# A change to a kernel

A Trainium2 kernel in raw Bass. Each change is traced through the code before it is run; then its result is given, and at the end why.

## The inputs

The reference program's inputs, by name, type and shape:

~~~text
x: float32 [8, 256, 256]
ctx_1024: float32 [8, 256, 256]
L0_attn_Wqkv: float32 [768, 256]
L0_attn_bqkv: float32 [768]
L0_attn_Wo: float32 [256, 256]
L0_attn_bo: float32 [256]
L0_xattn_Wq: float32 [256, 256]
L0_xattn_bq: float32 [256]
L0_xattn_Wk: float32 [256, 256]
L0_xattn_bk: float32 [256]
L0_xattn_Wv: float32 [256, 256]
L0_xattn_bv: float32 [256]
L0_xattn_gamma: float32 [256]
L0_xattn_beta: float32 [256]
L0_ffn_w_router: float32 [256, 8]
L0_ffn_wi: float32 [8, 256, 1024]
L0_ffn_wo: float32 [8, 1024, 256]
~~~

## The kernel

This version passes the check below. Parts that the changes do not touch are left out, as marked.

~~~python
from contextlib import ExitStack
import concourse.bass as bass
from concourse import mybir
F32 = mybir.dt.float32
BF16 = mybir.dt.bfloat16
U32 = mybir.dt.uint32
ALU = mybir.AluOpType
ACT = mybir.ActivationFunctionType
AX = mybir.AxisListType.X
P = 128
B, T, D = 8, 256, 256
H, HD, WIN = 16, 16, 64
C = D // P
HC = H // C
QT = T // P
NT = B * QT
G = H // 4
Q_SLOTS = (0, 1, 0, 1, 2, 0)
K_SLOTS = (0, 0, 1, 1, 0, 2)
SIDE = len(Q_SLOTS) * 16
KR = 6 * HD
MR = 3
KEYS0 = {"s": 192, "c": 256}
JOBS = 3 * G
E, TOPK, CAP, F = 8, 2, 160, 1024
GROUPS = 2
GB = B // GROUPS
GT = NT // GROUPS
FC = F // P
REST = CAP - P
ZW = 2 * D // 8
NG = E * TOPK * GT
ROW = D + 4
TOKENS = NT * P
NO_TOKEN = 1e9
ID, GATE, ID4 = D, D + 1, D + 2
BAD = 4096.0
NEG = -3.0e38
EPS = 1e-5
UNITS = [("s", 0), ("s", 1), ("s", 2), ("s", 3), ("c", 0), ("s", 4), ("c", 1), ("s", 5), ("c", 2), ("s", 6), ("c", 3), ("s", 7),
         ("c", 4), ("c", 5), ("c", 6), ("c", 7)]
UNIT_OF = {u: k for k, u in enumerate(UNITS)}
PAIRS = 4
TOK = 3
X1S = 4
WSLOTS = 4
XES = 5
X_SLOT = (0, 1, 2, 3, 0, 1, 2, 0)
X_TURN = (1, 1, 1, 1, 2, 2, 2, 3)
X_BEFORE = {4: 0, 5: 1, 6: 2, 7: 4}
LOADS = ((-20, 0), (-17.3, 1), (-16, 2), (-5, 3), (-4, 4), (2, 5), (6, 6), (14, 7), (22, 8), (26, 9))
PASSES = [(e, 0) for e in range(E)] + [(e, 1) for e in reversed(range(E))]
def first_slot(k):
    return JOBS * k + (2 if k >= 4 else 0)
def in_order():
    plan = []
    def add(slot, name, k, n=0):
        plan.append((slot, len(plan), name, k, n))
    for k, (layer, b) in enumerate(UNITS):
        n0 = first_slot(k)
        if layer == "s":
            for later, earlier in X_BEFORE.items():
                if earlier == b:
                    add(n0 + 9.6, "LX", UNIT_OF["s", later])
            if b == 3:
                add(n0 + 9.7, "LC", UNIT_OF["c", 2])
            for at, name in ((-19, "QS"), (-18, "SQ"), (-17.5, "KS"), (-16.5, "SK"), (8.5, "VS"), (20, "XB"),
                             (34, "Y2"), (35, "WO"), (36, "R3"), (36.8, "L3")):
                add(n0 + at, name, k)
        else:
            if b + TOK < B:
                add(n0 + 11.1, "LC", UNIT_OF["c", b + TOK])
            late = 2 if b == B - 1 else 0
            for at, name in ((-19, "KC"), (-18, "CK"), (late - 11.5, "XC"), (late - 10.2, "QC"), (late - 9.2, "SC"), (late - 6, "XA"), (10, "VC"),
                             (33.3, "FQ"), (34.4, "R1"), (35.2, "L1"), (37, "R2"), (37.7, "L2")):
                add(n0 + at, name, k)
            for at, name in ((38.4, "XS"), (38.5, "XR"), (40, "RT")) if b == B - 1 else ((39.4, "XS"), (39.5, "XR"), (40.9, "RT")):
                add(n0 + at, name, k)
        for j in range(JOBS):
            add(n0 + j, "N", k, j)
            add(n0 + 18 + j, "T", k, j)
        add(n0 + 12, "MP", k)
        add(n0 + 14, "MT", k)
        for g in range(G):
            add(n0 + 22.2 + 3 * g, "PV", k, g)
        add(n0 + 32.6, "YA", k)
        add(n0 + 32.9, "YB", k)
    for at, i in LOADS:
        add(at, "LD", i)
    for n in range(GROUPS):
        end = first_slot(UNIT_OF[("c", (n + 1) * GB - 1)]) + 41
        for at, name in ((0, "GA"), (1, "GP"), (2, "GC"), (3, "GD")):
            add(end + at, name, n)
        for i in range(TOPK * GT):
            add(end + 3.1 + 0.75 * i, "GS", n, i)
    begin = [195, 203, 210]
    while len(begin) < len(PASSES) + 1:
        begin.append(begin[-1] + 5.4)
    for x, t in enumerate(begin):
        if x < len(PASSES):
            add(t, "H0", x)
            add(t + 2, "H1", x)
            add(t + 3.2, "H2", x)
            add(184.5 + x if x < 2 else begin[x - 2] + 1.9, "EL", x)
            add(begin[0] - 1 if x == 0 else begin[x - 1] + 4, "XT", x)
        if x > 0:
            add(t + 0.8, "EY", x - 1)
            add(t + 1.5, "ES", x - 1)
    for i in range(WSLOTS):
        add(first_slot(12 + i) + 30.5, "WL", i)
        add(begin[i + 1] + 1, "WL", i + WSLOTS)
        add(begin[E + i + 1] + 1, "WL", E + i)
    for c in range(GB):
        add(begin[E] + 4.2 + 0.1 * c, "FL", 0, c)
        for at, name in ((2.6, "FM"), (2.8, "FR"), (4.5, "FF"), (4.6, "FN"), (4.9, "FS")):
            add(begin[E + 1 + c] + at, name, 0, c)
        add(begin[-1] + 1.6 + 0.01 * c, "FL", 1, c)
        for at, name in ((0, "FM"), (0.1, "FR"), (1.3, "FF"), (1.4, "FN"), (1.5, "FS")):
            add(begin[-1] + 2 + c + at, name, 1, c)
    return [seg[2:] for seg in sorted(plan)]
PLAN = in_order()
WORK_SEGS = ("QS", "KS", "VS", "KC", "XC", "QC", "VC", "FQ", "XR", "RT", "MT", "YA", "YB", "Y2", "WO", "GP", "XT", "H0", "H1", "H2", "EY")
WB = 3
WORK_TURN = {seg[0:2]: (i % WB, i // WB) for i, seg in enumerate(seg for seg in PLAN if seg[0] in WORK_SEGS)}
def weights_of(i):
    e = i if i < E else 2 * WSLOTS + 3 - i
    return e, e % WSLOTS
def weight_turn(e, n):
    return 1 if e < WSLOTS and n == 0 else 2 if e >= WSLOTS else 3
def attention_and_experts(nc: bass.Bass, a, out):
    with ExitStack() as ctx:
        def sb(name, shape, dt=F32):
            return ctx.enter_context(nc.sbuf_tensor(name, shape, dt))
        def sem(name):
            return ctx.enter_context(nc.semaphore(name))
        def sems(name, n):
            return [sem(f"{name}{i}") for i in range(n)]
        work = [ctx.enter_context(nc.psum_tensor(f"work{i}", [P, 512], F32)) for i in range(WB)]
        nat = [ctx.enter_context(nc.psum_tensor(f"nat{i}", [P, 512], F32)) for i in range(2)]
        byk = [ctx.enter_context(nc.psum_tensor(f"byk{i}", [P, 512], F32)) for i in range(2)]
        pv = ctx.enter_context(nc.psum_tensor("pv", [P, 512], F32))
        ident = sb("ident", [P, P])
        identb = sb("identb", [P, P], BF16)
        causal_q = sb("causal_q", [P, 1, P], BF16)
        window_q = sb("window_q", [P, 1, P], BF16)
        window_q1 = sb("window_q1", [P, 1, 192], BF16)
        causal_k = sb("causal_k", [P, 1, P], BF16)
        window_k0 = sb("window_k0", [P, 1, 192], BF16)
        window_k1 = sb("window_k1", [P, 1, P], BF16)
        mq0 = {"s": window_q, "c": causal_q}
        mq1 = {"s": window_q1, "c": causal_q}
        mk0 = {"s": window_k0, "c": causal_k}
        mk1 = {"s": window_k1, "c": causal_k}
# ... lines 154 to 170 left out
        PAIR_U = H * T
# ... lines 172 to 210 left out
        before = sb("before", [P, NG])
        pos = sb("pos", [P, GROUPS, TOPK * GT])
        slot = sb("slot", [P, GROUPS, TOPK * GT])
        late = sb("late", [P, GROUPS, TOPK * GT])
# ... lines 215 to 218 left out
        def flat(tile, names):
            return tile[tuple([slice(None)] * len(tile.shape))].rearrange(f"p {names} -> p ({names})")
# ... lines 221 to 235 left out
        x_dram = nc.dram_tensor("expert_x", [E * GROUPS * CAP, ROW], F32).ap()
        y_dram = nc.dram_tensor("token_y", [TOKENS + P + P // 4, D], F32).ap()
# ... lines 238 to 265 left out
        def wait(eng, semaphore, value):
            if value > 0:
                eng.wait_ge(semaphore, value)
        def computed(eng, name, k):
            b, n = WORK_TURN[name, k]
            eng.wait_ge(work_full[b], n + 1)
            return work[b]
        def emptied(eng, name, k):
            b, n = WORK_TURN[name, k]
            eng.wait_ge(work_free[b], n + 1)
        def released(name, k):
            return work_free[WORK_TURN[name, k][0]]
        def last_t(eng, k):
            eng.wait_ge(byk_full[(JOBS - 1) % 2], (JOBS * k + JOBS - 1) // 2 + 1)
        def walk(handlers):
            for name, k, n in PLAN:
                f = handlers.get(name)
                if f is not None:
                    layer, b = UNITS[k]
                    f(k, n, layer, b)
        def x_T(b):
            return xT[:, X_SLOT[b], :, :] if X_SLOT[b] < TOK else cT[:, TOK - 1, :, :]
        block = ctx.enter_context(nc.Block())
        @block.sync
        def _(sp):
# ... lines 291 to 293 left out
            def LX(k, n, layer, b):
                computed(sp, "VS", UNIT_OF["s", X_BEFORE[b]])
                sp.dma_start(x_T(b), a["x_T"][b]).then_inc(x_in[X_SLOT[b]], 16)
            def LC(k, n, layer, b):
                if b == 2:
                    computed(sp, "VS", UNIT_OF["s", 3])
                else:
                    computed(sp, "VC", UNIT_OF["c", b - TOK])
                sp.dma_start(cT[:, b % TOK, :, :], a["ctx_T"][b]).then_inc(c_in[b % TOK], 16)
            def stack_side(side, k):
                if k >= PAIRS:
                    last_t(sp, k - PAIRS)
                sp.wait_ge(split[side], k + 1)
                for i, part in enumerate(Q_SLOTS if side == "q" else K_SLOTS):
                    sp.dma_start(stack[side, k % PAIRS][i * HD:(i + 1) * HD, :, :], parts[side][:, k % 2, part, :, :])\
                        .then_inc(stacked[side][k % PAIRS], 16)
            def side_q(k, n, layer, b):
                stack_side("q", k)
            def side_k(k, n, layer, b):
                stack_side("k", k)
                if k < PAIRS:
                    if k == 0:
                        sp.wait_ge(pool_cols, 1)
                    sp.dma_start(stack["k", k][KR:KR + MR, :, :].rearrange("p h t -> p (h t)").rearrange("p (a b) -> p a b", b=P),
                                 onesb[0:MR, :].unsqueeze(1).broadcast_to([MR, H * T // P, P])).then_inc(ones_in[k], 16)
            def MT(k, n, layer, b):
                emptied(sp, "MT", k)
                for i in range(MR):
                    sp.dma_start(stack["q", k % PAIRS][KR + i:KR + i + 1, :, :], mT[i * H:(i + 1) * H, k % 2, :])\
                        .then_inc(m_rows[k % 2], 16)
            def EL(x, _, layer, b):
                e, n = PASSES[x]
                row = (e * GROUPS + n) * CAP
                if x == 0:
                    sp.wait_ge(pv_full, G * UNIT_OF["s", B - 1] + G)
                if x % E == 0:
                    for k in range(TOPK):
                        for half in range(2):
                            sp.wait_ge(put_done[k][half], GT // 2 * 16 * (n + 1))
                if x == 3:
                    for k in (14, 15):
# ... lines 335 to 342 left out
            y_v = y_dram[0:TOKENS, :].rearrange("(t p) d -> p t d", p=P)
            def XS(k, n, layer, b):
                sp.wait_ge(x2_ready, b + 1)
                sp.dma_start(y_v[:, b * QT:(b + 1) * QT, :], xres[:, b * QT:(b + 1) * QT, 0:D]).then_inc(x2_stored, 16)
            def FL(n, c, layer, _):
                b = n * GB + c
                if c == 0:
                    for i in range(2):
                        sp.wait_ge(y_stored[i], 32 * (E // 2) * (n + 1))
                sp.dma_start(xres[:, b * QT:(b + 1) * QT, 0:D], y_v[:, b * QT:(b + 1) * QT, :]).then_inc(got_in[c], 16)
            def FS(n, c, layer, _):
                b = n * GB + c
                sp.wait_ge(out_ready, b + 1)
                sp.dma_start(out_v[:, b * QT:(b + 1) * QT, :], xres[:, b * QT:(b + 1) * QT, 0:D]).then_inc(out_stored, 16)
# ... lines 357 to 359 left out
        def _(pe):
            def work_job(name, k, emit):
                b, n = WORK_TURN[name, k]
                wait(pe, work_free[b], n)
                emit(work[b]).then_inc(work_full[b], 1)
            def transposes(bank, srcs):
                for i, src in enumerate(srcs):
                    last = nc.tensor.transpose(bank[:, i * P:(i + 1) * P], src, ident[:, :])
                return last
            def by_feature(bank, w, m0, tokens):
                for m in range(C):
                    for c in range(C):
                        last = nc.tensor.matmul(bank[:, m * T:(m + 1) * T], w[:, c, m0 + m * P:m0 + (m + 1) * P], tokens[:, c, :],
                                                start=(c == 0), stop=(c == C - 1))
                return last
            def by_token(bank, w, n0, tokens):
                for t in range(QT):
                    for c in range(C):
                        last = nc.tensor.matmul(bank[:, t * D:(t + 1) * D], tokens[:, c, t * P:(t + 1) * P], w[:, c, n0:n0 + D],
                                                start=(c == 0), stop=(c == C - 1))
                return last
            def QS(k, n, layer, b):
                if b == 0:
                    pe.wait_ge(ws_in, 16)
                pe.wait_ge(x_in[X_SLOT[b]], 16 * X_TURN[b])
                work_job("QS", k, lambda bank: by_feature(bank, ws, 0, x_T(b)))
            def KS(k, n, layer, b):
                work_job("KS", k, lambda bank: by_feature(bank, ws, D, x_T(b)))
            def VS(k, n, layer, b):
                if b == 0:
                    pe.wait_ge(w_s_v_in, 16)
                work_job("VS", k, lambda bank: by_token(bank, ws, 2 * D, x_T(b)))
            def KC(k, n, layer, b):
                if b == 0:
                    pe.wait_ge(wc_in["k"], 16)
                pe.wait_ge(c_in[b % TOK], 16 * (b // TOK + 1))
                work_job("KC", k, lambda bank: by_feature(bank, wc["k"], 0, cT[:, b % TOK, :, :]))
            def VC(k, n, layer, b):
                if b == 0:
                    pe.wait_ge(wc_in["v"], 16)
                work_job("VC", k, lambda bank: by_token(bank, wc["v"], 0, cT[:, b % TOK, :, :]))
            def XC(k, n, layer, b):
                pe.wait_ge(x1_ready, b + 1)
                work_job("XC", k, lambda bank: transposes(
                    bank, [x1[:, b % X1S, t, c * P:(c + 1) * P] for c in range(C) for t in range(QT)]))
            def QC(k, n, layer, b):
                if b == 0:
                    pe.wait_ge(wc_in["q"], 16)
                emptied(pe, "XC", k)
                work_job("QC", k, lambda bank: by_feature(bank, wc["q"], 0, x1_T))
            def bank_scores(bank, mask, heads, w, at, emit_pair):
                mw = mask.shape[2]
                nc.tensor.matmul(bank[:, 0:heads * w].rearrange("p (h t) -> p h t", t=w)[:, :, at:at + mw], identb[:, :],
                                 mask[:, :, :].broadcast_to([P, heads, mw]), start=True, stop=False, skip_group_check=True)
                for i in range(heads):
                    lhsT, rhs = emit_pair(i)
                    last = nc.tensor.matmul(bank[:, i * w:(i + 1) * w], lhsT, rhs, start=False, stop=(i == heads - 1), skip_group_check=True)
                return last
            def N(k, j, layer, b):
# ... lines 419 to 431 left out
                else:
                    h0, w = 4 * g + 2 * (i - 1), KEYS0[layer]
                    last = bank_scores(bank, mq1[layer], 2, w, w - mq1[layer].shape[2],
                                       lambda h: (q[0:KR, h0 + h, P:T], ks[0:KR, h0 + h, T - w:T]))
                last.then_inc(nat_full[job % 2], 1)
            def MT(k, n, layer, b):
                pe.wait_ge(mp_ready, k + 1)
                def emit(bank):
                    o = bank[:, :].bitcast(BF16)
                    for t in range(QT):
                        last = nc.tensor.transpose(o[:, t * P:(t + 1) * P], mp[:, k % 2, t, :], identb[:, :])
                    return last
                work_job("MT", k, emit)
# ... lines 445 to 478 left out
            def Y1(name, t):
                def handle(k, n, layer, b):
                    pe.wait_ge(yT_ready, 2 * (k + 1))
                    work_job(name, k, lambda bank: transposes(bank, [yT[:, g, t * P:(t + 1) * P] for g in range(G)]))
                return handle
            def FQ(k, n, layer, b):
                work_job("FQ", k, lambda bank: transposes(
                    bank, [fq[:, b % X1S, c, t * P:(t + 1) * P] for t in range(QT) for c in range(C)]))
            def Y2(k, n, layer, b):
                pe.wait_ge(ynat_ready, b + 1)
                work_job("Y2", k, lambda bank: transposes(
                    bank, [ynat["s"][:, t, c * P:(c + 1) * P] for c in range(C) for t in range(QT)]))
            def WO(k, n, layer, b):
                if b == 0:
                    pe.wait_ge(w_s_o_in, 16)
                emptied(pe, "Y2", k)
                work_job("WO", k, lambda bank: by_token(bank, woT, 0, yn_T))
            def XR(k, n, layer, b):
                pe.wait_ge(x2_ready, b + 1)
                work_job("XR", k, lambda bank: transposes(
                    bank, [xres[:, b * QT + t, c * P:(c + 1) * P] for c in range(C) for t in range(QT)]))
            def RT(k, n, layer, b):
                if b == 0:
                    pe.wait_ge(wr_in, 16)
                emptied(pe, "XR", k)
                def emit(bank):
                    for t in range(QT):
                        for c in range(C):
                            last = nc.tensor.matmul(bank[:, t * 8:(t + 1) * 8], x2_T[:, c, t * P:(t + 1) * P], wr[:, c, :],
                                                    start=(c == 0), stop=(c == C - 1))
                    return last
                work_job("RT", k, emit)
            def GP(n, _, layer, b):
                pe.wait_ge(pool_consts, 1)
                pe.wait_ge(choice_ready, n + 1)
                def emit(bank):
                    nc.tensor.matmul(bank[:, 0:NG], tri[:, :], choice[:, n, :], start=True, stop=True)
                    return nc.tensor.matmul(bank[:, NG:2 * NG], onesb[:, :], choice[:, n, :], start=False, stop=True, skip_group_check=True)
                work_job("GP", n, emit)
            def XT(x, _, layer, b):
                pe.wait_ge(xe_in[x % XES], 32 * (x // XES + 1))
                def emit(bank):
                    for c in range(C):
                        for t, rows_of in ((0, P), (1, REST)):
                            mm = nc.tensor.transpose(bank[:, c * CAP + t * P:c * CAP + t * P + rows_of],
                                                     xe[x % XES][0:rows_of, t, c * P:(c + 1) * P], ident[0:rows_of, 0:rows_of])
                    return mm
                work_job("XT", x, emit)
# ... lines 527 to 532 left out
                    def emit(bank):
                        for i, f in enumerate(features):
                            for c in range(C):
                                mm = nc.tensor.matmul(bank[:, i * CAP:(i + 1) * CAP], wi[e % WSLOTS][:, c, f * P:(f + 1) * P],
                                                      xeT[x % 2][:, c, :], start=(c == 0), stop=(c == C - 1))
                        return mm
                    work_job(name, x, emit)
                return handle
            def EY(x, _, layer, b):
                e, n = PASSES[x]
                pe.wait_ge(wo_in[e % WSLOTS], 16 * weight_turn(e, n))
                for name in ("H0", "H1", "H2"):
                    emptied(pe, name, x)
                def emit(bank):
                    for f in range(FC):
                        nc.tensor.matmul(bank[:, 0:D], hT[x % 2][:, f, 0:P], wo[e % WSLOTS][:, f, :], start=(f == 0), stop=(f == FC - 1))
                    for f in range(FC):
                        for j in range(4):
                            mm = nc.tensor.matmul(bank[32 * j:32 * j + REST, D:D + ZW], hT[x % 2][:, f, P:CAP],
                                                  wo[e % WSLOTS][:, f, j * ZW:(j + 1) * ZW], start=(f == 0), stop=(f == FC - 1),
                                                  skip_group_check=True)
                    return mm
                work_job("EY", x, emit)
# ... lines 556 to 560 left out
        def _(act):
            nc.scalar.preload_act_table_set("natural_log_exp_and_others")
            def two(bank):
                return bank[:, :].rearrange("p (a b) -> p a b", a=2)
            def biased(dst, name, k, first, func):
                bank = computed(act, name, k)
                for m in range(C):
                    last = nc.scalar.activation(dst[:, m, :], bank[:, m * T:(m + 1) * T], func, bias=bias[:, first + m:first + m + 1])
                return last
            def parts_free(side, k):
                if k >= 2:
                    act.wait_ge(stacked[side][(k - 2) % PAIRS], SIDE * ((k - 2) // PAIRS + 1))
            def QS(k, n, layer, b):
                if b == 0:
                    act.wait_ge(bias_in, 16)
                parts_free("q", k)
                biased(parts["q"][:, k % 2, 0, :, :], "QS", k, 0, ACT.Identity).then_inc(part0["q"], 1)
            def KS(k, n, layer, b):
                parts_free("k", k)
                biased(parts["k"][:, k % 2, 0, :, :], "KS", k, C, ACT.Identity).then_inc(part0["k"], 1)
            def QC(k, n, layer, b):
                if b >= X1S:
                    computed(act, "FQ", UNIT_OF["c", b - X1S])
                elif b == 1:
                    act.wait_ge(cleared, 16)
                parts_free("q", k)
                biased(parts["q"][:, k % 2, 0, :, :], "QC", k, 2 * C, ACT.Relu).then_inc(part0["q"], 1)
                biased(fq[:, b % X1S, :, :], "QC", k, 2 * C, ACT.Relu).then_inc(released("QC", k), 1)
            def KC(k, n, layer, b):
                parts_free("k", k)
                if b > 0:
                    act.wait_ge(split["k"], UNIT_OF["c", b - 1] + 1)
                biased(parts["k"][:, k % 2, 0, :, :], "KC", k, 3 * C, ACT.Relu).then_inc(part0["k"], 1)
                biased(fk[:, :, :], "KC", k, 3 * C, ACT.Relu).then_inc(released("KC", k), 1)
            def copy_out(name, dst, prior=None):
                def handle(k, n, layer, b):
                    bank = computed(act, name, k)
                    if prior is not None and b > 0:
                        computed(act, prior, UNIT_OF[layer, b - 1])
                    nc.scalar.activation(dst[:, :, :], two(bank), ACT.Copy).then_inc(released(name, k), 1)
                return handle
            def MT(k, n, layer, b):
                bank = computed(act, "MT", k)
                wait(act, m_rows[k % 2], 16 * MR * (k // 2))
                nc.scalar.activation(mT[:, k % 2, :], bank[0:MR * H, :].bitcast(BF16)[:, 0:T], ACT.Copy).then_inc(released("MT", k), 1)
            def T_(k, j, layer, b):
                job = JOBS * k + j
# ... lines 608 to 617 left out
                nc.scalar.activation(dst, src, ACT.Exp, scale=0.25).then_inc(exp_ready, 1)
            def PV(k, g, layer, b):
                if g % 2 == 0:
                    return
                if g == 1 and k > 0:
                    computed(act, "YA", k - 1)
                    computed(act, "YB", k - 1)
                act.wait_ge(pv_full, G * k + g + 1)
                nc.scalar.activation(yT[:, g - 1:g + 1, :], two(pv), ACT.Copy).then_inc(yT_ready, 1)
            def rstd_of(norm, number, y, variance, log):
                if norm == "s" and number == 0:
                    act.wait_ge(eps_ready, 1)
                act.wait_ge(var_ready[norm], number + 1)
                nc.scalar.activation(log, variance, ACT.Ln, bias=eps[:, :]).then_inc(lnv_ready[norm], 1)
                act.wait_ge(lnv_ready[norm], number + 1)
                nc.scalar.activation(y, log, ACT.Exp, scale=-0.5).then_inc(rstd_ready[norm], 1)
            def R1(k, n, layer, b):
                rstd_of("c", 2 * b, rstd["c"][:, :], mv["c"][:, :, 1], lnv["c"][:, :])
            def R2(k, n, layer, b):
                rstd_of("c", 2 * b + 1, rstd["c"][:, :], mv["c"][:, :, 1], lnv["c"][:, :])
            def R3(k, n, layer, b):
                rstd_of("s", b, rstd["s"][:, :], mv["s"][:, :, 1], lnv["s"][:, :])
            def GC(n, _, layer, b):
                act.wait_ge(diff_ready, n + 1)
                nc.scalar.activation(expd[:, n * GT:(n + 1) * GT, :], diff[:, n * GT:(n + 1) * GT, :], ACT.Exp).then_inc(expd_ready, 1)
            def LD(i, n, layer, b):
                if i == 0:
# ... lines 645 to 664 left out
                else:
                    nc.scalar.dma_start(wr[:, :, :], a["w_router"]).then_inc(wr_in, 16)
            def WL(i, n, layer, b):
                if i < WSLOTS:
                    last_t(act, 12 + i)
                else:
                    computed(act, "EY", i - WSLOTS if i < E else i)
                e, slot_of = weights_of(i)
                nc.scalar.dma_start(wi[slot_of], a["ffn_wi"][e]).then_inc(wi_in[slot_of], 16)
                nc.scalar.dma_start(wo[slot_of], a["ffn_wo"][e]).then_inc(wo_in[slot_of], 16)
            def clear(k, n, layer, b):
                if b == 0:
                    act.wait_ge(zeros_ready, 1)
                    nc.scalar.dma_start(x_dram.rearrange("(p n a) d -> p n (a d)", p=P, a=4),
                                        no_rows.unsqueeze(1).broadcast_to([P, E * GROUPS * CAP // P // 4, 4 * ROW])).then_inc(cleared, 16)
            def XT(x, _, layer, b):
                bank = computed(act, "XT", x)
                if x >= 2:
                    computed(act, "H2", x - 2)
                nc.scalar.activation(xeT[x % 2][:, :, :], bank[:, 0:C * CAP].rearrange("p (c t) -> p c t", c=C), ACT.Copy)\
                    .then_inc(released("XT", x), 1)
            def hidden(name, features):
                def handle(x, _, layer, b):
                    bank = computed(act, name, x)
                    if x >= 2:
                        computed(act, "EY", x - 2)
                    n = len(features)
                    nc.scalar.activation(hT[x % 2][:, features[0]:features[-1] + 1, :],
                                         bank[:, 0:n * CAP].rearrange("p (f t) -> p f t", f=n), ACT.Relu).then_inc(released(name, x), 1)
                return handle
            def FR(n, c, layer, _):
                b = n * GB + c
                t = slice(b * QT, (b + 1) * QT)
                rstd_of("out", b, last_rstd[:, t], last_mv[:, t, 1], last_log[:, t])
            def FN(n, c, layer, _):
                b = n * GB + c
                act.wait_ge(shift_ready, b + 1)
                for t in range(b * QT, (b + 1) * QT):
                    last = nc.scalar.activation(xres[:, t, 0:D], xres[:, t, 0:D], ACT.Identity, bias=last_shift[:, t:t + 1],
                                                scale=last_rstd[:, t:t + 1])
                last.then_inc(out_ready, 1)
            walk({"QS": QS, "KS": KS, "KC": KC, "QC": QC, "XC": copy_out("XC", x1_T), "Y2": copy_out("Y2", yn_T, "WO"),
                  "XR": copy_out("XR", x2_T, "RT"), "MT": MT, "T": T_, "PV": PV, "R1": R1, "R2": R2, "R3": R3, "GC": GC, "XB": clear, "LD": LD, "WL": WL,
                  "XT": XT, "H0": hidden("H0", range(0, 3)), "H2": hidden("H2", range(6, 8)), "FR": FR, "FN": FN})
        @block.vector
        def _(dve):
            V = nc.vector
            seq = [0]
            def link(ins):
                seq[0] += 1
                ins.then_inc(dve_seq, 1)
                dve.wait_ge(dve_seq, seq[0])
# ... lines 717 to 732 left out
            def SQ(k, n, layer, b):
                split_psum("q", "QS", k, b, 0, resq)
            def SK(k, n, layer, b):
                split_psum("k", "KS", k, b, C, res_sk)
            def LD(i, n, layer, b):
                if i in (2, 3):
                    link(V.memset(vone["sc"[i - 2]][:, :, :, :, :], 1.0))
            def SC(k, n, layer, b):
                dve.wait_ge(part0["q"], k + 1)
                emptied(dve, "QC", k)
                wait(dve, split["q"], k)
                p = [parts["q"][:, k % 2, i, :, :] for i in range(3)]
                link(V.tensor_tensor(resq[:, :, :], fq[:, b % X1S, :, :], p[0], ALU.subtract))
                link(V.tensor_copy(p[1], resq[:, :, :]))
                V.tensor_tensor(p[2], resq[:, :, :], p[1], ALU.subtract).then_inc(split["q"], 1)
            def v_out(name, k, layer, b):
                if b == 0:
                    dve.wait_ge(rows_in, 16)
                if b >= 2:
                    dve.wait_ge(pv_full, G * UNIT_OF[layer, b - 2] + G)
                bank = computed(dve, name, k)
                return V.tensor_tensor(vone[layer][:, b % 2, :, :, 0:HD], bank[:, :].rearrange("p (t h d) -> p t h d", t=QT, h=H),
                                       bv[layer].unsqueeze(1).broadcast_to([P, QT, D]).rearrange("p t (h d) -> p t h d", h=H), ALU.add)
            def VS(k, n, layer, b):
                v_out("VS", k, layer, b).then_inc(released("VS", k), 1)
            def VC(k, n, layer, b):
                v_out("VC", k, layer, b).then_inc(released("VC", k), 1)
            def N(k, j, layer, b):
                job = JOBS * k + j
                g, i = divmod(j, 3)
                bank = nat[job % 2]
                dve.wait_ge(nat_full[job % 2], job // 2 + 1)
                if i == 0:
                    dst, src = negm[:, k % 2, 0, 4 * g:4 * g + 4], bank[:, :].rearrange("p (h k) -> p h k", h=4)
                else:
                    w = KEYS0[layer]
                    dst = negm[:, k % 2, 1, 4 * g + 2 * i - 2:4 * g + 2 * i]
                    src = bank[:, 0:2 * w].rearrange("p (h k) -> p h k", h=2)
                V.tensor_reduce(dst, src, AX, ALU.max, negate=True).then_inc(nat_free[job % 2], 1)
            def MP(k, n, layer, b):
                for i in range(2):
                    dve.wait_ge(nat_free[i], JOBS // 2 * (k + 1))
                if k >= 2:
                    computed(dve, "MT", k - 2)
                m, p = negm[:, k % 2, :, :], [mp[:, k % 2, :, i * H:(i + 1) * H] for i in range(3)]
                link(V.tensor_copy(p[0], m))
                link(V.tensor_tensor(rm[:, :, :], m, p[0], ALU.subtract))
                link(V.tensor_copy(p[1], rm[:, :, :]))
                V.tensor_tensor(p[2], rm[:, :, :], p[1], ALU.subtract).then_inc(mp_ready, 1)
            def moments(layer):
                for t in range(QT):
                    i = V.bn_stats(stats[layer][:, t, :], r[layer][:, t, :])
                link(i)
                for t in range(QT):
                    i = V.bn_aggr(mv[layer][:, t, :], stats[layer][:, t, :])
                i.then_inc(var_ready[layer], 1)
            def newton_step(y, variance, tmp):
                link(V.tensor_tensor(tmp, y, y, ALU.mult))
                link(V.scalar_tensor_tensor(out=tmp, in0=variance, scalar=EPS, in1=tmp, op0=ALU.add, op1=ALU.mult))
                link(V.tensor_scalar(tmp, tmp, -0.5, 1.5, ALU.mult, ALU.add))
                link(V.tensor_tensor(y, y, tmp, ALU.mult))
            def refine(layer, number):
                dve.wait_ge(rstd_ready[layer], number + 1)
                newton_step(rstd[layer][:, :], mv[layer][:, :, 1], newton[:, :])
            def Y1(name, t):
                def handle(k, n, layer, b):
                    bank = computed(dve, name, k)
                    if layer == "s" and b > 0:
                        computed(dve, "Y2", UNIT_OF["s", b - 1])
                    y = bank[:, :].rearrange("p (h d) -> p h d", h=H)
                    link(V.reciprocal(rec[:, t, :], y[:, :, HD]))
                    i = V.tensor_tensor(ynat[layer][:, t, :].rearrange("p (h d) -> p h d", h=H), y[:, :, 0:HD],
                                        rec[:, t, :].unsqueeze(2).broadcast_to([P, H, HD]), ALU.mult)
                    i.then_inc(released(name, k), 1)
                    if layer == "s" and t == QT - 1:
                        emptied(dve, "YA", k)
                        emptied(dve, "YB", k)
                        V.sem_inc(ynat_ready, 1)
                return handle
            def FQ(k, n, layer, b):
                bank = computed(dve, "FQ", k)
                for name in ("YA", "YB"):
                    emptied(dve, name, k)
                for t in range(QT):
# ... lines 817 to 819 left out
                    i = V.tensor_tensor(o, q, y, ALU.add)
                i.then_inc(released("FQ", k), 1)
                emptied(dve, "FQ", k)
                moments("c")
# ... lines 824 to 829 left out
                link(i)
            def L1(k, n, layer, b):
                refine("c", 2 * b)
                dve.wait_ge(x1b_ready, b + 1)
                for t in range(QT):
                    i = V.scalar_tensor_tensor(out=r["c"][:, t, :], in0=r["c"][:, t, :], scalar=rstd["c"][:, t:t + 1],
                                               in1=x1[:, b % X1S, t, :], op0=ALU.mult, op1=ALU.add)
                link(i)
                moments("c")
            def scaled(layer, dst_of):
                for t in range(QT):
                    i = V.tensor_scalar(dst_of(t), r[layer][:, t, :], mv[layer][:, t, 0:1], rstd[layer][:, t:t + 1],
                                        ALU.subtract, ALU.mult)
                return i
            def L2(k, n, layer, b):
                refine("c", 2 * b + 1)
                scaled("c", lambda t: xres[:, b * QT + t, 0:D]).then_inc(x2_ready, 1)
            def WO(k, n, layer, b):
                bank = computed(dve, "WO", k)
                dve.wait_ge(xb_ready, b + 1)
                V.tensor_tensor(r["s"][:, :, :], bank[:, :].rearrange("p (t d) -> p t d", t=QT), xres[:, b * QT:(b + 1) * QT, 0:D],
                                ALU.add).then_inc(released("WO", k), 1)
                emptied(dve, "WO", k)
                moments("s")
            def L3(k, n, layer, b):
                refine("s", b)
                scaled("s", lambda t: x1[:, b % X1S, t, :]).then_inc(x1_ready, 1)
            def RT(k, n, layer, b):
                bank = computed(dve, "RT", k)
                V.tensor_copy(logits[:, b * QT:(b + 1) * QT, :], bank[:, 0:QT * 8].rearrange("p (t e) -> p t e", t=QT))\
                    .then_inc(released("RT", k), 1)
            def GA(n, _, layer, b):
                emptied(dve, "RT", UNIT_OF["c", (n + 1) * GB - 1])
                tiles = slice(n * GT, (n + 1) * GT)
# ... lines 864 to 866 left out
                V.tensor_tensor(diff[:, tiles, :], top[:, tiles, :], top[:, tiles, 0:1].broadcast_to([P, GT, 8]), ALU.subtract)\
                    .then_inc(diff_ready, 1)
                for t in range(n * GT, (n + 1) * GT):
                    i = V.max_index(topi[:, t, :], top[:, t, :], logits[:, t, :])
                link(i)
                link(V.tensor_copy(idxf[:, tiles, :], topi[:, tiles, 0:TOPK]))
                dve.wait_ge(pool_consts, 1)
                by_choice = choice[:, n, :].rearrange("p (e k t) -> p t e k", e=E, k=TOPK)
                for k in range(TOPK):
                    i = V.tensor_tensor(by_choice[:, :, :, k], iota_e[:, :].unsqueeze(1).broadcast_to([P, GT, E]),
                                        idxf[:, tiles, k].unsqueeze(2).broadcast_to([P, GT, E]), ALU.is_equal)
                i.then_inc(choice_ready, 1)
                for k in range(TOPK):
                    i = V.scalar_tensor_tensor(out=slot[:, n, k * GT:(k + 1) * GT], in0=idxf[:, tiles, k],
                                               scalar=float(GROUPS * CAP), in1=gbase[:, n, k * GT:(k + 1) * GT], op0=ALU.mult, op1=ALU.add)
            def GC(n, _, layer, b):
                bank = computed(dve, "GP", n)
                upto, sums = bank[:, 0:NG], bank[:, NG:2 * NG]
                link(V.tensor_tensor_scan(before[:, :], goes_on[:, :], sums, 0.0, ALU.mult, ALU.add))
                link(V.tensor_tensor(before[:, :], before[:, :], sums, ALU.subtract))
                i = V.tensor_tensor(before[:, :], before[:, :], upto, ALU.add)
                i.then_inc(released("GP", n), 1)
                emptied(dve, "GP", n)
                link(V.tensor_tensor(before[:, :], before[:, :], choice[:, n, :], ALU.mult))
                link(V.tensor_reduce(pos[:, n, :], before[:, :].rearrange("p (e kt) -> p kt e", e=E), AX, ALU.add))
                V.tensor_scalar(late[:, n, :], pos[:, n, :], float(CAP), BAD, ALU.is_gt, ALU.mult)
                link(V.tensor_tensor(slot[:, n, :], slot[:, n, :], pos[:, n, :], ALU.add))
                link(V.tensor_tensor(slot[:, n, :], slot[:, n, :], late[:, n, :], ALU.add))
                V.tensor_copy(put[:, n * TOPK * GT:(n + 1) * TOPK * GT], slot[:, n, :]).then_inc(routed, 1)
            def GD(n, _, layer, b):
                tiles = slice(n * GT, (n + 1) * GT)
                dve.wait_ge(expd_ready, n + 1)
                link(V.tensor_reduce(esum[:, tiles], expd[:, tiles, :], AX, ALU.add))
                link(V.reciprocal(esum[:, tiles], esum[:, tiles]))
                V.tensor_tensor(gates[:, tiles, :], expd[:, tiles, 0:TOPK], esum[:, tiles].unsqueeze(2).broadcast_to([P, GT, TOPK]), ALU.mult)\
                    .then_inc(gates_ready, 1)
            def H1(x, _, layer, b):
                bank = computed(dve, "H1", x)
                if x >= 2:
                    computed(dve, "EY", x - 2)
                V.tensor_scalar(hT[x % 2][:, 3:6, :], bank[:, 0:3 * CAP].rearrange("p (f t) -> p f t", f=3), 0.0, None, ALU.max)\
                    .then_inc(released("H1", x), 1)
            def EY(x, _, layer, b):
                bank = computed(dve, "EY", x)
                if x >= 2:
                    dve.wait_ge(y_stored[x % 2], 32 * (x // 2))
                x_e = xe[x % XES]
                if x == 0:
                    dve.wait_ge(pool_cols, 1)
                V.tensor_scalar(target[:, x % 2, 0:1], x_e[:, 0, ID:ID + 1], spare[:, 0:1], None, ALU.min)
                V.tensor_scalar(target[:, x % 2, 1:2], x_e[:, 1, ID4:ID4 + 1], quarter[:, :], spare[:, 1:2], ALU.add, ALU.min).then_inc(targets, 1)
                V.tensor_scalar(ye[x % 2][:, 1, 0:ZW], bank[:, D:D + ZW], x_e[:, 1, GATE:GATE + 1], None, ALU.mult)
                V.tensor_scalar(ye[x % 2][:, 0, :], bank[:, 0:D], x_e[:, 0, GATE:GATE + 1], None, ALU.mult).then_inc(released("EY", x), 1)
            def FM(n, c, layer, _):
                b = n * GB + c
                dve.wait_ge(got_in[c], 16 * (n + 1))
                tiles = range(b * QT, (b + 1) * QT)
                for t in tiles:
                    i = V.bn_stats(last_stats[:, t, :], xres[:, t, 0:D])
                link(i)
                for t in tiles:
                    i = V.bn_aggr(last_mv[:, t, :], last_stats[:, t, :])
                i.then_inc(var_ready["out"], 1)
            def FF(n, c, layer, _):
                b = n * GB + c
                dve.wait_ge(rstd_ready["out"], b + 1)
                tiles = slice(b * QT, (b + 1) * QT)
                newton_step(last_rstd[:, tiles], last_mv[:, tiles, 1], last_newton[:, tiles])
                V.scalar_tensor_tensor(out=last_shift[:, tiles], in0=last_mv[:, tiles, 0], scalar=-1.0, in1=last_rstd[:, tiles],
                                       op0=ALU.mult, op1=ALU.mult).then_inc(shift_ready, 1)
            walk({"LD": LD, "SQ": SQ, "SK": SK, "SC": SC, "VS": VS, "VC": VC, "N": N, "MP": MP, "YA": Y1("YA", 0), "YB": Y1("YB", 1),
                  "FQ": FQ, "L1": L1, "L2": L2, "WO": WO, "L3": L3, "RT": RT, "GA": GA, "GC": GC, "GD": GD,
                  "H1": H1, "EY": EY, "FM": FM, "FF": FF})
        @block.gpsimd
        def _(pool):
            g_ = nc.gpsimd
            seq = [0]
            def link(ins):
                seq[0] += 1
                ins.then_inc(pool_seq, 1)
                pool.wait_ge(pool_seq, seq[0])
            def keep(m, base, cm, step):
                return g_.affine_select(out=m[:, :, :], in_=m[:, :, :], compare_op=ALU.is_ge, fill=NEG, base=base,
                                        pattern=[[0, 1], [step, m.shape[2]]], channel_multiplier=cm)
            g_.memset(ident[:, :], 0.0)
            g_.memset(identb[:, :], 0.0)
            for m in (causal_q, window_q, window_q1, causal_k, window_k0, window_k1):
                last = g_.memset(m[:, :, :], 0.0)
            link(last)
            g_.affine_select(out=identb[:, :], in_=identb[:, :], compare_op=ALU.not_equal, fill=1.0, base=0,
                             pattern=[[-1, P]], channel_multiplier=1)
            g_.affine_select(out=ident[:, :], in_=ident[:, :], compare_op=ALU.not_equal, fill=1.0, base=0,
                             pattern=[[-1, P]], channel_multiplier=1).then_inc(ident_ready, 1)
            keep(causal_q, 0, 1, -1)
            keep(window_q, 0, 1, -1)
            keep(window_q1, P - WIN, 1, -1)
            keep(causal_k, 0, -1, 1)
            keep(window_k0, 0, -1, 1)
            link(keep(window_k1, 0, -1, 1))
            keep(window_q, WIN - 1, -1, 1)
            keep(window_q1, -1, -1, 1)
            keep(window_k0, WIN - 1, 1, -1)
            keep(window_k1, WIN - 1, 1, -1).then_inc(masks_ready, 1)
            g_.memset(no_rows, NO_TOKEN).then_inc(zeros_ready, 1)
            for j in range(P // REST):
                link(g_.memset(quarter[j * REST:(j + 1) * REST, :], float(j)))
            link(g_.iota(spare[:, 0:1], [[0, 1]], base=TOKENS, channel_multiplier=1, allow_small_or_imprecise_dtypes=True))
            link(g_.iota(spare[:, 1:2], [[0, 1]], base=4 * (TOKENS + P), channel_multiplier=1, allow_small_or_imprecise_dtypes=True))
            g_.memset(onesb[:, :], 1.0).then_inc(pool_cols, 1)
            g_.memset(tri[:, :], 1.0)
            g_.memset(goes_on[:, :], 1.0)
            for n in range(GROUPS):
                g_.memset(gbase[:, n, :], float(n * CAP - 1))
            link(g_.iota(iota_e[:, :], [[1, E]], base=0, channel_multiplier=0, allow_small_or_imprecise_dtypes=True))
            link(g_.memset(goes_on[:, :].rearrange("p (a b) -> p a b", b=TOPK * GT)[:, :, 0:1], 0.0))
# ... lines 982 to 987 left out
            def put_gates(tile, tiles, k):
                g_.tensor_copy(xres[:, tile:tile + tiles, GATE], gates[:, tile:tile + tiles, k]).then_inc(ids_ready, 1)
            def CK(k, n, layer, b):
                pool.wait_ge(part0["k"], k + 1)
                emptied(pool, "KC", k)
                wait(pool, split["k"], k)
                p = [parts["k"][:, k % 2, i, :, :] for i in range(3)]
                link(g_.tensor_tensor(resk[:, :, :], fk[:, :, :], p[0], ALU.subtract))
                link(g_.tensor_copy(p[1], resk[:, :, :]))
                g_.tensor_tensor(p[2], resk[:, :, :], p[1], ALU.subtract).then_inc(split["k"], 1)
            def XB(k, n, layer, b):
                if b == 0:
                    pool.wait_ge(xres_in, 16)
                if b == 0:
                    pool.wait_ge(rows_in, 16)
                x_b = xres[:, b * QT:(b + 1) * QT, 0:D]
                g_.tensor_tensor(x_b, x_b, bo.unsqueeze(1).broadcast_to([P, QT, D]), ALU.add).then_inc(xb_ready, 1)
            def XA(k, n, layer, b):
                pool.wait_ge(x1_ready, b + 1)
                computed(pool, "XC", k)
                x1_b = x1[:, b % X1S, :, :]
                g_.tensor_tensor(x1_b, x1_b, beta.unsqueeze(1).broadcast_to([P, QT, D]), ALU.add).then_inc(x1b_ready, 1)
            def VC(k, n, layer, b):
                emptied(pool, "VC", k)
                v = vone["c"][:, b % 2, :, :, 0:HD]
                g_.tensor_scalar(v, v, 0.0, None, ALU.max).then_inc(v_ready, 1)
            def GS(n, i, layer, b):
                k, j = divmod(i, GT)
                half = j // (GT // 2)
                tile = n * GT + j
                if i == 0:
                    pool.wait_ge(routed, n + 1)
                    pool.wait_ge(gates_ready, n + 1)
                    pool.wait_ge(x2_ready, GB * (n + 1))
                    if n == 0:
                        pool.wait_ge(numbered, 1)
# ... lines 1024 to 1026 left out
                if k == 1 and j % (GT // 2) == 0:
                    pool.wait_ge(put_done[0][half], GT // 2 * 16 * (n + 1))
                    put_gates(tile, GT // 2, 1)
                    pool.wait_ge(ids_ready, 3 * n + half + 2)
                col = n * (TOPK * GT) + i
                pool.indirect_dma_start(out=x_dram, out_offset=bass.IndirectOffsetOnAxis(ap=put[:, col:col + 1], axis=0),
                                        in_=xres[:, tile, :], in_offset=None, bounds_check=E * GROUPS * CAP - 1, oob_is_err=False)\
                    .then_inc(put_done[k][half], 16)
            def ES(x, _, layer, b):
                emptied(pool, "EY", x)
                pool.wait_ge(targets, x + 1)
                if x % E == 0:
                    pool.wait_ge(x2_stored, 16 * GB * (x // E + 1))
                if x > 0:
                    pool.wait_ge(y_stored[(x - 1) % 2], 32 * ((x - 1) // 2 + 1))
                pool.indirect_dma_start(out=y_dram, out_offset=bass.IndirectOffsetOnAxis(ap=target[:, x % 2, 0:1], axis=0),
                                        in_=ye[x % 2][:, 0, :], in_offset=None, compute_op=ALU.add).then_inc(y_stored[x % 2], 16)
                pool.indirect_dma_start(out=y_dram.rearrange("n (j d) -> (n j) d", j=4),
                                        out_offset=bass.IndirectOffsetOnAxis(ap=target[:, x % 2, 1:2], axis=0),
                                        in_=ye[x % 2][:, 1, 0:ZW], in_offset=None, compute_op=ALU.add).then_inc(y_stored[x % 2], 16)
            walk({"CK": CK, "XB": XB, "XA": XA, "VC": VC, "GS": GS, "ES": ES})
def by_partition(a):
    import numpy as np
    n, m = a.shape
    return np.ascontiguousarray(a.reshape(n // P, P, m).transpose(1, 0, 2))
def by_place_in_head(a):
    import numpy as np
    shape = a.shape[:-1]
    return np.ascontiguousarray(np.moveaxis(a.reshape(shape + (HC, C, HD)), (-3, -2, -1), (-1, -3, -2)).reshape(shape + (D,)))
# ... lines 1056 to 1075 left out
def kernel(**inputs):
# ... lines 1077 to 1081 left out
    for name, array in laid_out({name: np.asarray(array) for name, array in inputs.items()}).items():
        arrays[f"in_{name}"] = np.ascontiguousarray(array)
        a[name] = nc.dram_tensor(f"in_{name}", array.shape, mybir.dt.from_np(array.dtype), kind="ExternalInput").ap()
    out = nc.dram_tensor("out", [B, T, D], F32, kind="ExternalOutput").ap()
# ... lines 1086 to 1089 left out
~~~

## The check

Each version is built for the chip and then run in the instruction-level simulator with its race detector on. The run must end, and the outputs must be finite and agree with the reference within bounds. A version can fail by a data race, a semaphore race, a deadlock, NaN or inf, wrong values, a read of memory that it has not written, or a refusal by the build. The simulator fills memory that was never written with NaN and refuses most reads of bytes that still belong to an earlier tile.

## Change 1, to the kernel above

~~~diff
--- before.py
+++ after.py
@@ -49,13 +49,25 @@
 X_TURN = (1, 1, 1, 1, 2, 2, 2, 3)
 X_BEFORE = {4: 0, 5: 1, 6: 2, 7: 4}
 LOADS = ((-20, 0), (-17.3, 1), (-16, 2), (-5, 3), (-4, 4), (2, 5), (6, 6), (14, 7), (22, 8), (26, 9))
+CLOSING = {
+    14: ((198.8, "FQ"), (200.0, "R1"), (200.25, "L1"), (201.1, "R2"), (201.3, "L2"), (202.1, "XS"), (202.5, "XR"), (203.5, "RT")),
+    15: ((207.1, "FQ"), (207.9, "R1"), (208.2, "L1"), (208.8, "R2"), (209.0, "L2"), (210.5, "XS"), (210.6, "XR"), (211.4, "RT")),
+}
 PASSES = [(e, 0) for e in range(E)] + [(e, 1) for e in reversed(range(E))]
+def t_slot(k, j):
+    last = len(UNITS) - 1
+    if k == last:
+        return 199.6 + 0.6 * j
+    if k == last - 1 and j >= 6:
+        return 194 + 0.6 * (j - 6)
+    return first_slot(k) + 18 + j
 def first_slot(k):
     return JOBS * k + (2 if k >= 4 else 0)
 def in_order():
     plan = []
     def add(slot, name, k, n=0):
         plan.append((slot, len(plan), name, k, n))
+    last = len(UNITS) - 1
     for k, (layer, b) in enumerate(UNITS):
         n0 = first_slot(k)
         if layer == "s":
@@ -71,44 +83,49 @@
             if b + TOK < B:
                 add(n0 + 11.1, "LC", UNIT_OF["c", b + TOK])
             late = 2 if b == B - 1 else 0
-            for at, name in ((-19, "KC"), (-18, "CK"), (late - 11.5, "XC"), (late - 10.2, "QC"), (late - 9.2, "SC"), (late - 6, "XA"), (10, "VC"),
-                             (33.3, "FQ"), (34.4, "R1"), (35.2, "L1"), (37, "R2"), (37.7, "L2")):
+            for at, name in ((-19, "KC"), (-18, "CK"), (late - 11.5, "XC"), (late - 10.2, "QC"), (late - 9.2, "SC"), (late - 6, "XA"), (10, "VC")):
                 add(n0 + at, name, k)
-            for at, name in ((38.4, "XS"), (38.5, "XR"), (40, "RT")) if b == B - 1 else ((39.4, "XS"), (39.5, "XR"), (40.9, "RT")):
-                add(n0 + at, name, k)
+            for at, name in CLOSING.get(k, ((n0 + 33.3, "FQ"), (n0 + 34.4, "R1"), (n0 + 35.2, "L1"), (n0 + 37, "R2"), (n0 + 37.7, "L2"),
+                                            (n0 + 39.4, "XS"), (n0 + 39.5, "XR"), (n0 + 40.9, "RT"))):
+                add(at, name, k)
         for j in range(JOBS):
             add(n0 + j, "N", k, j)
-            add(n0 + 18 + j, "T", k, j)
+            add(t_slot(k, j), "T", k, j)
         add(n0 + 12, "MP", k)
-        add(n0 + 14, "MT", k)
+        add(n0 + 14 if k < last else 195.6, "MT", k)
         for g in range(G):
-            add(n0 + 22.2 + 3 * g, "PV", k, g)
-        add(n0 + 32.6, "YA", k)
-        add(n0 + 32.9, "YB", k)
+            add(n0 + 22.2 + 3 * g if k < last - 1 else t_slot(k, 3 * g + 2) + (1.1 if g < G - 1 else 0.5), "PV", k, g)
+        add(n0 + 32.6 if k < last - 1 else (198.6, 206.9)[k - last + 1], "YA", k)
+        add(n0 + 32.9 if k < last - 1 else (198.7, 207.0)[k - last + 1], "YB", k)
     for at, i in LOADS:
         add(at, "LD", i)
-    for n in range(GROUPS):
-        end = first_slot(UNIT_OF[("c", (n + 1) * GB - 1)]) + 41
-        for at, name in ((0, "GA"), (1, "GP"), (2, "GC"), (3, "GD")):
-            add(end + at, name, n)
-        for i in range(TOPK * GT):
-            add(end + 3.1 + 0.75 * i, "GS", n, i)
-    begin = [195, 203, 210]
+    end = first_slot(UNIT_OF["c", GB - 1]) + 41
+    for at, name in ((end, "GA"), (end + 1, "GP"), (end + 2, "GC"), (end + 3, "GD")):
+        add(at, name, 0)
+    for at, name in ((211.5, "GA"), (212.6, "GP"), (212.8, "GC"), (213.0, "GD")):
+        add(at, name, 1)
+    for i in range(TOPK * GT):
+        add(end + 3.1 + 0.75 * i, "GS", 0, i)
+        add(213.1 + 0.6 * i, "GS", 1, i)
+    begin = [194.9, 201.2, 207.5, 213.4]
     while len(begin) < len(PASSES) + 1:
         begin.append(begin[-1] + 5.4)
-    for x, t in enumerate(begin):
-        if x < len(PASSES):
-            add(t, "H0", x)
-            add(t + 2, "H1", x)
-            add(t + 3.2, "H2", x)
-            add(184.5 + x if x < 2 else begin[x - 2] + 1.9, "EL", x)
-            add(begin[0] - 1 if x == 0 else begin[x - 1] + 4, "XT", x)
-        if x > 0:
-            add(t + 0.8, "EY", x - 1)
-            add(t + 1.5, "ES", x - 1)
+    h_slots = {0: (194.9, 195.9, 197.2), 1: (201.2, 203.0, 204.8), 2: (208.4, 209.6, 210.4)}
+    e_slots = {0: (199.0, 199.2, 199.5), 1: (207.3, 208.6, 209.2), 2: (212.2, 213.2, 216.2), 3: (begin[4] + 0.8, begin[4] + 0.81, 222.3)}
+    t_slots = {0: 194.0, 1: 198.9, 2: 207.2, 3: 211.0}
+    l_slots = {0: 184.5, 1: 185.5, 2: 196.9, 3: 200.0, 4: 204.9, 5: 209.3, 6: 216.3, 7: 222.4}
+    for x in range(len(PASSES)):
+        t = begin[x]
+        for name, at in zip(("H0", "H1", "H2"), h_slots.get(x, (t, t + 2, t + 3.2))):
+            add(at, name, x)
+        add(t_slots.get(x, begin[x - 1] + 2.6), "XT", x)
+        add(l_slots.get(x, begin[x - 3] + 1.9), "EL", x)
+        t = begin[x + 1]
+        for name, at in zip(("EY", "EV", "ES"), e_slots.get(x, (t + 0.8, t + 0.81, t + 1.5))):
+            add(at, name, x)
     for i in range(WSLOTS):
-        add(first_slot(12 + i) + 30.5, "WL", i)
-        add(begin[i + 1] + 1, "WL", i + WSLOTS)
+        add(first_slot(12 + i) + 30.5 if i < 2 else (197.3, 206.5)[i - 2], "WL", i)
+        add(200.3 if i == 0 else begin[i + 1] + 1, "WL", i + WSLOTS)
         add(begin[E + i + 1] + 1, "WL", E + i)
     for c in range(GB):
         add(begin[E] + 4.2 + 0.1 * c, "FL", 0, c)
@@ -906,7 +923,7 @@
                     computed(dve, "EY", x - 2)
                 V.tensor_scalar(hT[x % 2][:, 3:6, :], bank[:, 0:3 * CAP].rearrange("p (f t) -> p f t", f=3), 0.0, None, ALU.max)\
                     .then_inc(released("H1", x), 1)
-            def EY(x, _, layer, b):
+            def EV(x, _, layer, b):
                 bank = computed(dve, "EY", x)
                 if x >= 2:
                     dve.wait_ge(y_stored[x % 2], 32 * (x // 2))
@@ -936,7 +953,7 @@
                                        op0=ALU.mult, op1=ALU.mult).then_inc(shift_ready, 1)
             walk({"LD": LD, "SQ": SQ, "SK": SK, "SC": SC, "VS": VS, "VC": VC, "N": N, "MP": MP, "YA": Y1("YA", 0), "YB": Y1("YB", 1),
                   "FQ": FQ, "L1": L1, "L2": L2, "WO": WO, "L3": L3, "RT": RT, "GA": GA, "GC": GC, "GD": GD,
-                  "H1": H1, "EY": EY, "FM": FM, "FF": FF})
+                  "H1": H1, "EV": EV, "FM": FM, "FF": FF})
         @block.gpsimd
         def _(pool):
             g_ = nc.gpsimd
~~~

### Trace

1. The hunks in order.
   - `CLOSING` gives units 14 and 15 absolute slots for FQ, R1, L1, R2, L2, XS, XR and RT.
   - `t_slot` moves the T segments of unit 14 (j >= 7) and of all unit 15.
   - MT of unit 15 goes to 195.6. PV, YA and YB of units 14 and 15 move.
   - GA, GP, GC, GD and GS of group 1 move to 211.5 and after.
   - `begin` becomes 194.9, 201.2, 207.5, 213.4, then steps of 5.4. Its tables place H0 to H2, XT, EL, EY, EV and ES.
   - WL 2, 3 and 4 get new slots.
   - On the vector engine, handler `EY` becomes `EV`, which frees the EY work bank and writes `target` and `ye`.
   - No tensor's shape or address changes.

2. Names and indices.
   - `WORK_SEGS` still holds "EY", not "EV", and `EV` calls `computed(dve, "EY", x)`, so the key exists.
   - `walk` reads `UNITS[k]` with k = x at most 15, which is in range.
   - `begin` has 17 entries and `begin[x + 1]` peaks at 16. Negative indices for small x only feed unused `get` defaults.
   - `first_slot` is defined after `t_slot`, but is called only when PLAN is made.

3. All engines walk one PLAN, so deadlock needs a wait on something later in PLAN. The work jobs are listed from the change on:
   XT0 194.0, H0_0 194.9, MT15 195.6, H1_0 195.9, H2_0 197.2, XR13 197.5, YA14 198.6, YB14 198.7, FQ14 198.8, RT13 and XT1 near 198.9, EY0 199.0, H0_1 201.2, XR14 202.5, H1_1 203.0, RT14 203.5, H2_1 204.8, YA15 206.9, YB15 207.0, FQ15 207.1, XT2 207.2, EY1 207.3, H0_2 208.4, H1_2 209.6, H2_2 210.4, XR15 210.6, XT3 211.0, RT15 211.4, EY2 212.2, GP1 212.6, H0_3 213.4, H1_3 215.4, XT4 216.0, H2_3 216.6.
   The near tie of RT13 and XT1 is resolved once, in the shared PLAN.

4. Does a late EV let PE need the bank too early? A bank returns after three jobs.
   - EV0 at 199.2 precedes H0_1.
   - EY1's bank is next used by H2_2 at 210.4; EV1 is at 208.6.
   - EY2's bank is next used by H1_3 at 215.4; EV2 is at 213.2.
   - EY3 is at 219.6, EV3 at 219.61, and the next job follows at 220.8.
   `wait(pe, work_free[b], n)` is therefore met by an earlier entry each time, and the data order holds because PE waits for that release.

5. What precedes EV2 on the vector queue: RT15 211.4, GA 211.5, GC 212.8, GD 213.0. GC needs GP1, which PE issues at 212.6, before it stops at H1_3. GD needs `expd_ready` from the scalar GC at 212.8, which needs `diff_ready` from GA. GA's `emptied` RT15 is the vector engine's own prior release. No cycle forms.

6. Reuse of `ye` and `target`. EV2 waits `y_stored[0]` >= 32 (ES0, 199.5). EV3 waits `y_stored[1]` >= 32 (ES1, 209.2). EV4 at 225.01 waits 64 (ES2, 216.2). EV5 waits 64 on the other semaphore (ES3, 222.3). ES x waits `targets` x + 1 and `emptied` EY x, and ES x-1's completion, so accumulating DMAs stay serial from pass to pass.

7. Reuse of `hT` and `xeT`. H0_3 (213.4) waits EY1 (207.3), H0_4 (218.8) waits EY2, H0_5 (224.2) waits EY3 (219.6). From x = 4 on, XT now sits before H2 of x-1: XT4 at 216.0 writes `xeT[0]` after `computed(act, "H2", 2)`, while H2_3 reads `xeT[1]`. The parity separates them. XT5 at 221.4 waits H2_3 at 216.6.

8. Attention of units 14 and 15.
   - T(14,11) is at 197.0 and PV(14,3) at 197.5. T(15,0) is at 199.6, T(15,11) at 206.2, PV(15,3) at 206.7.
   - Before, T up to 3g+4 preceded PV g; now at most 3g+3 does, so the exp buffers need no more room. Their own waits are in lines left out.
   - MP15 is at 194, MT15 at 195.6, and its m rows go out before EL2 at 196.9.
   - PV(15,1) at 203.7 waits YA14 and YB14, at 198.6 and 198.7.

9. Shared `mv["c"]`, `rstd["c"]` and `r["c"]`. L2_13 is at 195.7; FQ14 198.8, R1 200.0, L1 200.25, R2 201.1, L2 201.3; then FQ15 207.1 to L2 209.0. Each R waits `var_ready`, each L waits `rstd_ready`, and slots follow that chain. For `x2_T`, XR14 (202.5) waits RT13, and XR15 (210.6) waits RT14 (203.5).

10. Weights. WL2 at 197.3 waits T(14,11) at 197.0, and WL3 at 206.5 waits T(15,11) at 206.2. WL4 at 200.3 waits EY0 at 199.0. It still precedes WL3, but loads slot 0 with its own semaphores, whose order e0, e4 is kept. WL5 208.5, WL6 214.4 and WL7 219.8 follow EY1, EY2 and EY3.

11. Loads of `xe`. EL5 at 209.3 reuses slot 0 after EV0; EL6 216.3 after EV1; EL7 222.4 after EV2; EL8 226.1 after EV3. The wait itself, and EL3's wait on units 14 and 15, are left out. If EL3 holds the sync queue until the attention work of unit 15 ends near 206.7, only XS14 and later EL stand behind it, and XT3 at 211.0 is the first needing it. Before, XT3 at 214 bounded that wait to events now all earlier.

12. Does GS of group 1 from 213.1 collide with EL5 to EL7? `gbase` puts group 1 at row `n * CAP` inside each expert, so rows are disjoint from pass 0 to 7 reads; the old plan overlapped GS1 with EL7 too. GS1 ends at 222.1, before EL8, which waits all four `put_done` at 128. ES2 at 216.2 falls within GS1 on the pool queue and depends only on EV2 and ES1. Gates for k = 1 still wait `put_done[0][half]`.

13. ES0 waits `x2_stored` >= 64, with XS12 and XS13 possibly in flight, as at its old slot. ES8 at `begin[9] + 1.5` waits 128, which needs all eight stores; XS15 is at 210.5. FL group 0 at 244.6 follows ES7 at 241.9.

14. Weighing. No wait points forward in PLAN and every buffer keeps its semaphore. The riskiest access is EY's bank, released by the separate EV; `wait(pe, work_free[b], n)` with EV1 before H2_2 and EV2 before H1_3 closes it. Residual doubt lies in left-out waits of EL, T and PV. The forecast is that the version passes.

Verdict before the run: it passes the check (chance of passing: 88 in 100).

### Result

The version passed the check. It also gave the right result on a Trainium2 chip.

## Why change 1 passed

A near version deadlocked:

~~~text
DeadlockException: Deadlock detected!
simulate(): machine quiescent with 9 timeline(s) still parked — deadlock:
  Core 0: PE waits for ACT, ACT waits for PE.
  Core 0: PE is stuck at I-3840 (EventSemaphore, just before kernel.py:384): yT_ready (Sem142) is 31 and must be >= 32. ACT I-5903 (Activation, kernel.py:643) would add 1, but comes 2 instructions after I-5900, where ACT is stuck.
  Core 0: ACT is stuck at I-5900 (EventSemaphore, just before kernel.py:701): work_full2 (Sem130) is 49 and must be >= 51. PE I-3844 (Matmult, kernel.py:384) would add 1, but comes 4 instructions after I-3840, where PE is stuck; 25 more instructions would add to it.
[cut]
~~~

From that version to this one:

~~~diff
--- before.py
+++ after.py
@@ -95,5 +95,5 @@
         add(n0 + 14 if k < last else 195.6, "MT", k)
         for g in range(G):
-            add(n0 + 22.2 + 3 * g if k < last - 1 else t_slot(k, 3 * g + 2) + 1.1, "PV", k, g)
+            add(n0 + 22.2 + 3 * g if k < last - 1 else t_slot(k, 3 * g + 2) + (1.1 if g < G - 1 else 0.5), "PV", k, g)
         add(n0 + 32.6 if k < last - 1 else (198.6, 206.9)[k - last + 1], "YA", k)
         add(n0 + 32.9 if k < last - 1 else (198.7, 207.0)[k - last + 1], "YB", k)
~~~

All five engines walk one sorted `PLAN`, so the plan cannot deadlock if each wait is met by the same or an earlier entry; this rule comes from the code. The place that decided the near version is the end of unit 15. `t_slot(15, 11)` is 199.6 + 6.6 = 206.2. With `(1.1 if g < G - 1 else 0.5)`, the last PV sits at 206.7, ahead of YA at 206.9, YB at 207.0 and XT of pass 2 at 207.2.

The near version used 1.1 for every g, which put that PV at 207.3, behind all three. In PE's YA handler `pe.wait_ge(yT_ready, 2 * (k + 1))` asks for 32. The last increment comes from ACT's PV with g = 3, so the count stayed at 31. PE's own PV also stood behind that wait, so `pv_full` could not have advanced either.

ACT had reached XT of pass 2 first. YA, YB, FQ and XT are four consecutive work jobs over three banks, so YA of unit 15 and XT of pass 2 share a bank. That fits `work_full2` at 49 with 51 needed: YA would give 50 and XT 51. The message prints no handler names, so this pairing is likely, from counts and order. Unit 14 was safe even with 1.1: 198.1 against YA at 198.6.

The trace in hindsight. The forecast was right. Steps 3 and 8 hold the deciding numbers: YA15 206.9 and YB15 207.0 in one, PV(15,3) 206.7 in the other. Neither compares them with the `yT_ready` wait, and step 14 asserts "No wait points forward in PLAN" without that comparison, naming the EY bank as riskiest instead. The result settles for this program the doubts left in step 8 about the exp buffers' waits and in step 11 about EL3's wait, both resting on left-out lines. EL's wait before reusing `xe` was also unseen.

To carry over. When fractional slots in a shared plan are retimed, compare each producer's slot with its consumer's on every engine, the last loop index first, here PV with g = 3 against YA and YB of the same unit.
